# A change to a kernel

A Trainium2 kernel in raw Bass. Each change is traced through the code before it is run; then its result is given, and at the end why.

## The inputs

From the reference program:

~~~python
kernel_name = 'mk_cond_resid_d2_seqx_r2_552d44'
~~~

The reference program's inputs, by name, type and shape:

~~~text
x: float32 [4, 1024, 512]
itok_B_0_15: int32 [4]
itok_B_0_2: int32 [4]
L0_cond_fc1_w: float32 [2048, 512]
L0_cond_fc1_b: float32 [2048]
L0_cond_fc2_w: float32 [384, 2048]
L0_cond_fc2_b: float32 [384]
L0_cond_experts_w: float32 [16, 128, 2048]
L0_cond_experts_b: float32 [16, 128]
L1_cond_W1: float32 [512, 128]
L1_cond_b1: float32 [128]
L1_cond_v: float32 [128]
~~~

## The kernel

This version passes the check below. Parts that the changes do not touch are left out, as marked.

~~~python
import concourse.bass as bass
from concourse import mybir
from contextlib import ExitStack
NB, SEQ, D = 4, 1024, 512
HID, SHARED, PART = 2048, 384, 128
A = 128
P = 128
TT = 512
HC, DC, OC = HID // P, D // P, D // P
CH = SEQ // P
CT = TT // P
NEG = -1.0e30
GROUPS = 4
OUTS = 4
BC = CH // 2
TRI = slice(0, P)
# ... lines 17 to 20 left out
MW = P + 3 * CH + 4
R_FC1, R_FC2, R_B1, R_V, R_EXP = 0, HC, HC + SHARED // P, HC + SHARED // P + 1, HC + SHARED // P + 2
NFIX, NBR = R_EXP, R_EXP + NB
PAIRS = HC // 2
KH = DC // 2
# ... lines 26 to 41 left out
HEAD_SPLITS = [(x, k) for x in (B11, B21, B22, T1, T2, T3, T4) for k in range(KH)]
X_SUMS = [T1, T3, T2, T4]
NX = BLOCKS * KH
A21, B12 = S3, T1
# ... lines 46 to 52 stand in the diff
POST_P = {(0, 2): [("ysum", oc) for oc in range(OC)], (1, 0): [("x1", oc) for oc in range(OC)], (1, 1): [("attn",)],
          (1, 2): [("xn", 0), ("xn", 1)], (2, 0): [("score",), ("xn", 2)], (2, 1): [("xn", 3), ("stats",)],
          (2, 2): [("mT",)], (3, 0): [("bc", 0), ("bc", 1), ("expE",), ("expB",), ("expM",), ("scan",), ("expPW", 0)],
          (3, 1): [("sums",), ("total",)], (3, 2): [("den",)],
          (4, 0): [("rd", 0, BC), ("rd", BC, CH), ("expPW", 1)], (4, 1): [("pool", 0)], (4, 2): [("pool", 1)],
          (5, 0): [("pool", 2)], (5, 1): [("pool", 3)], (5, 2): [("pool", 4)], (6, 0): [("pool", 5)],
          (6, 1): [("pool", 6), ("pool", 7)]}
DENS, DENS_TAIL = [(0, BC), (BC, CH)], [(0, CH)]
POST_U = {1: [("ysum", oc) for oc in range(OC)], 2: [("x1", 0)], 3: [("x1", 1)], 4: [("x1", 2)], 5: [("x1", 3)],
          6: [("attn",)], 7: [("xn", 0), ("xn", 1)], 9: [("xn", 2), ("xn", 3)], 11: [("score",)]}
PREP_U = {0: [("xc", 0), ("xs", 0)], 2: [("xc", 1), ("xs", 1)], 3: [("xc", 2)], 4: [("xc", 3), ("xs", 2)],
          5: [("xc", 4), ("xc", 5)], 6: [("xs", 3)], 7: [("xc", 6)], 8: [("xc", 7), ("xs", 4)], 9: [("xc", 8)],
          10: [("xc", 9), ("xs", 5)], 11: [("xc", 10), ("xs", 6)], 12: [("xc", 11), ("xc", 12)], 13: [("xs", 7)], 14: [("xc", 13)]}
EX_P = [(0, 1), (1, 0), (1, 2), (2, 1)]
# ... lines 67 to 88 stand in the diff
        nonlocal job
        out = []
        for task in tasks:
            out.append((task, job))
            job += task[0] in BANK
        return out
    if kind == "tail":
# ... lines 96 to 105 left out
FIRST, J0 = body("first")
LOOP, J = body("loop")
TAIL, _ = body("tail")
BODIES = {"first": FIRST, "loop": LOOP, "tail": TAIL}
JB, JB_TAIL = 2, 8
assert J % JB == 0 and (J0 + (NB - 1) * J) % JB == 0
# ... lines 112 to 121 stand in the diff
def w2_turn(kind, b, n):
    mine = n // W2R + 1
    return mine - HC // W2R if kind == "first" else b * (UNITS // W2R) + (mine - HC // W2R)
def hs_before(b, n):
    return (b, n - HSR) if n >= HSR else (b, {0: -2, 1: -1, 2: -3}[n])
def build(nc, x, tok_e, tok_t, fc1_w, fc2_w, exp_w, exp_b, W1, biases, out):
# ... lines 128 to 130 left out
    with ctx:
        begins = {}
        def sb(name, shape, dt=f32):
            begins[name] = (nc.sbuf_base + 31) // 32 * 32
            return ctx.enter_context(nc.sbuf_tensor(name, shape, dt))
        def over(host, name, tiles):
            return nc.alloc_sbuf_tensor_at(name, [P, tiles, TT], f32, offset=begins[host])
        def pb(name):
            return ctx.enter_context(nc.psum_tensor(name, [P, 512], f32))
        def sem(name):
            return ctx.enter_context(nc.semaphore(name))
        w1s = nc.dram_tensor("w1s", (PAIRS, P, BLOCKS, 2, W), f32, kind="Internal").ap()
        w2s = nc.dram_tensor("w2s", (HC, P, 2, SHARED), f32, kind="Internal").ap()
        exs = nc.dram_tensor("exs", (NB + 1, HC, P, 2, PART), f32, kind="Internal").ap()
# ... lines 145 to 158 left out
        ident = sb("ident", [P, P])
        ones = sb("ones", [P, P])
        rep = sb("rep", [P, GROUPS, 32])
        K0, KS, KP, KC = (sb(n, [P, MW]) for n in ("K0", "KS", "KP", "KC"))
        kt = sb("kt", [P, MW])
        TM = sb("TM", [P, MW])
# ... lines 165 to 169 left out
        sel = sb("sel", [P, CH])
# ... lines 171 to 175 left out
        DG = sb("DG", [P, CH])
        st = sb("st", [P, 2 * CH + 1])
        t88, m0 = sb("t88", [P, CH]), sb("m0", [P, P])
        mc = sb("mc", [P, 1])
        m8, mT = sb("m8", [P, P]), sb("mT", [P, CH])
        Ef = sb("Ef", [P, CH])
        rd = sb("rd", [P, CH])
        Pf = x1T[:, 0:2, :].rearrange("p a n -> p (a n)")
# ... lines 184 to 194 left out
        groups = E4f[:, :].rearrange("p (c n) -> p c n", n=P + 1)
        xhead = [hst[:, 8 + i, :] for i in range(4)]
        xfull, last_rows = hst[:, 0:CH, :], hst[:, CH:2 * CH, :]
        th = [gb[:, 0, :], exth[:, 1, :]]
# ... lines 199 to 204 stand in the diff
        hp = [hA, hF, jb[0], jb[1]]
        xr_in, xhead_in = [sem(f"xr_in{i}") for i in range(4)], [sem(f"xhead_in{i}") for i in range(4)]
        xres_in = [sem(f"xres_in{i}") for i in range(OC)]
        w1raw_in, w2raw_in = [sem(f"w1raw_in{i}") for i in range(2)], [sem(f"w2raw_in{i}") for i in range(4)]
        w1_in, w1_out = [sem(f"w1_in{g}") for g in range(4)], [sem(f"w1_out{g}") for g in range(4)]
        w2_in, w2_out = [sem(f"w2_in{i}") for i in range(W2R)], [sem(f"w2_out{i}") for i in range(W2R)]
        ex_in, ex_out = sem("ex_in"), [sem(f"ex_out{i}") for i in range(2)]
        bias_in, expb_in, W1_in, type_in = sem("bias_in"), sem("expb_in"), sem("W1_in"), sem("type_in")
        out_put = [sem(f"out_put{i}") for i in range(OUTS)]
        zeros_done = sem("zeros_done")
        const_done, mask_done = sem("const_done"), sem("mask_done")
        gstep = sem("gstep")
        vz_done = sem("vz_done")
        job_done = sem("job_done")
        bank_read = [sem(f"bank_read{i}") for i in range(JB_TAIL)]
        fc1_done, fc2_done = sem("fc1_done"), sem("fc2_done")
        snap_done, add_done, gelu_done = sem("snap_done"), sem("add_done"), sem("gelu_done")
        hshi, hslo = sem("hshi"), sem("hslo")
        w1hi, w1lo, w2hi, w2lo = sem("w1hi"), sem("w1lo"), sem("w2hi"), sem("w2lo")
        exhi, exlo = sem("exhi"), sem("exlo")
        w1sum = sem("w1sum")
        W1hi, W1lo = sem("W1hi"), sem("W1lo")
        xsum, hsum, xhi, xlo, xnhi = sem("xsum"), sem("hsum"), sem("xhi"), sem("xlo"), sem("xnhi")
        b12hi, b12lo, plain_in = sem("b12hi"), sem("b12lo"), sem("plain_in")
        ysum, x1hi, x1lo = sem("ysum"), sem("x1hi"), sem("x1lo")
        chain = sem("chain")
        exp_done = sem("exp_done")
        passed = sem("passed")
        Ehi, Elo = sem("Ehi"), sem("Elo")
        P_in, PWhi, Plo, Wlo = sem("P_in"), sem("PWhi"), sem("Plo"), sem("Wlo")
        reset = sem("reset")
# ... lines 236 to 241 stand in the diff
        def upto(t):
            return t[:, 1:1 + 2 * (P + 1)].rearrange("c (a n) -> c a n", n=P + 1)[:, :, 0:P]
        def short_of(t):
            return t[:, :].rearrange("c (a n) -> c a n", n=P + 3)[:, :, 0:P]
# ... lines 246 to 248 left out
        def wait_used(eng, kind, b, pos):
            eng.wait_ge(bank_read[bank_of(kind, pos)], bank_turn(kind, b, pos) + 1)
# ... lines 251 to 253 left out
        def run(eng, part):
            part("first", 0)
            with eng.Fori(1, NB) as b:
                part("loop", b)
            part("tail", NB)
# ... lines 259 to 278 left out
        def _(sp):
            def x_rows(b, d, t):
                return batch_of(x, b)[:, d * P:(d + 1) * P, t * TT:(t + 1) * TT].rearrange("o p n -> (o p) n")
            def load_x(b, k, j):
                i, t = X_BLOCK_ROWS[j]
                sp.dma_start(xr[j], x_rows((b + 1) % NB, i * KH + k, t)).then_inc(xr_in[j], 16)
# ... lines 285 to 324 left out
            def put_rows(kind, b, tasks):
                if kind == "tail":
                    tasks = [(("pool", c), at(kind, "p", ("pool", c))) for c in SENT]
                for task, pos in tasks:
# ... lines 329 to 332 left out
                    if kind == "tail" and c in SHARED_ROWS:
                        sp.wait_ge(shared_row, SHARED_ROWS.index(c) + 1)
                    elif kind == "tail":
                        sp.wait_ge(bank_read[bank_of(kind, pos)], bank_turn(kind, b, pos) + 1)
# ... lines 337 to 421 left out
            def second_half(kind, b):
                gate(sp, mask_done, b)
                sp.dma_start(ty[:, :], batch_of(tok_t, b).rearrange("(o n) -> o n", o=1).to_broadcast([P, 1])).then_inc(type_in, 16)
                for u in range(HC):
                    n = 14 + u
                    if u in X_LOADS:
                        tiles, split, total = X_LOADS[u]
# ... lines 429 to 484 left out
            for i in range(OUTS):
                sp.wait_ge(out_put[i], 16 * NB * CH // OUTS)
            for i in range(4):
                sp.wait_ge(xr_in[i], 16 * (2 * NB + 1))
                sp.wait_ge(w1_in[i], 16 * ((NB - 1) * PAIRS + 1))
            for i in range(2):
                sp.wait_ge(ex_out[i], 64 * NB)
            sp.wait_ge(ex_in, 16 * (4 * NB + 1))
            for i in range(2):
                sp.wait_ge(w2_in[i], 32 * (HC // W2R + 1 + UNITS // W2R * (NB - 1)))
        @block.gpsimd
        def _(pool):
# ... lines 497 to 506 left out
            def sum_w1(p):
# ... lines 508 to 510 left out
                nc.gpsimd.tensor_tensor(wS[:, 0, :], raw[:, 2, :], raw[:, 3, :], ALU.add).then_inc(w1sum, 1)
# ... lines 512 to 517 left out
            nc.gpsimd.memset(E4[:, 0:CT, :].bitcast(f32), 0.0).then_inc(zeros_done, 1)
            pool.dma_start(bcol[:, 0:NFIX], biases).then_inc(bias_in, 16)
            link(nc.gpsimd.memset(ident[:, :], 0.0))
            mark(ident[:, :], -1, P, 1, equal=True, fill=1.0).then_inc(const_done, 1)
# ... lines 522 to 564 left out
            def row_sums(b):
# ... lines 566 to 570 left out
                nc.gpsimd.tensor_tensor(short_of(FG), short_of(FG), twice(m8), ALU.add).then_inc(den_in, 1)
                nc.gpsimd.tensor_tensor(m0[:, :], s8[:, :], m8[:, :], ALU.add).then_inc(den_in, 1)
# ... lines 573 to 577 left out
                nc.gpsimd.tensor_tensor(m0[:, :], m0[:, :], FG[:, 0:P], ALU.add).then_inc(den_in, 1)
                gate(pool, den_in, b * NIN + (6 - NIN))
                nc.gpsimd.tensor_tensor(m0[:, :], m0[:, :], FG[:, P + 3:2 * P + 3], ALU.add).then_inc(den_in, 1)
# ... lines 581 to 583 left out
            def part(kind, b):
# ... lines 585 to 602 left out
                nc.gpsimd.tensor_tensor(TM[:, :], TM[:, :], K0[:, :], ALU.add).then_inc(mask_done, 1)
                row_sums(b)
                if kind == "tail":
                    for i, c in enumerate(SHARED_ROWS):
                        pool.wait_ge(scaled, i + 1)
                        nc.gpsimd.tensor_tensor(last_rows[:, c, :], last_rows[:, c, :], xfull[:, c, :], ALU.add).then_inc(shared_row, 1)
                    return
                for p in range(PAIRS):
                    for k in range(3):
                        for task, pos in LOOP["p", p, k]:
                            if task[0] == "pool":
                                c = task[1]
                                wait_used(pool, kind, b, pos)
                                nc.gpsimd.tensor_tensor(oo[:, c % OUTS, :], oo[:, c % OUTS, :], xnl[:, c, :].bitcast(f32),
                                                        ALU.add).then_inc(row_sum, 1)
            run(pool, part)
        @block.tensor
        def _(pe):
# ... lines 621 to 624 left out
            def product(kind, b, p, i):
# ... lines 626 to 640 left out
                for k in range(KH):
# ... lines 642 to 644 left out
                    last = three(bank[:, :], w1c[:, w, 0, cols], w1c[:, w, 1, cols], xch[:, x_, k, :], xcl[:, x_, k, :],
                                 k == 0 and i in (P1, P5, P2), k == KH - 1, i not in (P1, P5, P2))
                last.then_inc(fc1_done, 1)
            def plain_pair():
                for i, (w, x_, m) in enumerate(PLAIN):
                    pe.wait_ge(w1lo, PLAIN_W.index(w) + 1)
                    for k in range(KH):
# ... lines 652 to 657 left out
                        last = three(hp[m][:, :], w1c[:, w, 0, cols], w1c[:, w, 1, cols], xh, xl, i < 4 and k == 0, i >= 4 and k == KH - 1)
                    if i > 0:
                        last.then_inc(fc1_done, 1)
# ... lines 661 to 676 left out
            def attn(kind, b, place, tiles, pos):
                t, T = half_of(place, b)
                bank = jb[bank_of(kind, pos)]
                xh, xl = (x1he, x1le) if kind == "tail" else (x1h[t], x1l[t])
                if kind == "first":
                    pe.wait_ge(W1lo, 1)
                for dc in tiles:
                    pe.wait_ge(x1hi, T * OC + (dc + 1))
                    nc.tensor.matmul(bank[:, :], W1h[:, dc, :], xh[:, dc, :], start=dc == 0, stop=False)
                    nc.tensor.matmul(bank[:, :], W1l[:, dc, :], xh[:, dc, :], start=False, stop=False)
                    pe.wait_ge(x1lo, T * OC + (dc + 1))
                    last = nc.tensor.matmul(bank[:, :], W1h[:, dc, :], xl[:, dc, :], start=False, stop=dc == DC - 1)
# ... lines 689 to 696 stand in the diff
                bank = jb[bank_of(kind, pos)]
                t, T = half_of(place, b)
                wait(pe, bank_read[bank_of(kind, pos)], bank_turn(kind, b, pos))
                if task[0] == "xn":
                    c = task[1]
                    if kind == "first" and c == 0:
                        pe.wait_ge(const_done, 1)
                    pe.wait_ge(ysum, T * OC + OC)
                    for i in range(OC):
                        last = nc.tensor.transpose(bank[:, i * P:(i + 1) * P], x1T[:, i, c * P:(c + 1) * P], ident[:, :])
                elif task[0] == "attn":
                    last = attn(kind, b, place, range(DC) if kind != "tail" else [DC - 1], pos)
                elif task[0] == "score":
                    wait_used(pe, kind, b, at(kind, place, ("attn",)))
                    if kind == "first":
                        pe.wait_ge(vz_done, 1)
                    for i in range(CT):
                        last = nc.tensor.matmul(bank[32 * i:32 * i + 32, 0:P], vz[:, t, :], th[t][:, i * P:(i + 1) * P],
                                                start=True, stop=True, tile_position=(0, 32 * i))
                elif task[0] == "stats":
                    pe.wait_ge(chain, b * NCHAIN + (DIAG - NCHAIN))
                    nc.tensor.matmul(bank[:, CH:2 * CH], ones[:, :], DG[:, :], start=True, stop=True)
                    nc.tensor.matmul(bank[:, 0:CH], s8[:, :], sel[:, :], start=True, stop=True)
                    last = nc.tensor.matmul(bank[:, 2 * CH:2 * CH + 1], rep[:, :, :].rearrange("c g k -> c (g k)"),
                                            F8[:, P:P + 1], start=True, stop=True)
# ... lines 722 to 727 stand in the diff
                        c = task[1] * CT + i
                        last = nc.tensor.transpose(bank[:, i * P:(i + 1) * P], mT[:, c:c + 1].to_broadcast([P, P]), ident[:, :])
# ... lines 730 to 735 stand in the diff
                        last = nc.tensor.matmul(bank[:, :], E4[:, c, :], xnl[:, c, :], start=False, stop=(c == CH - 1))
                elif task[0] == "total":
                    pe.wait_ge(den_scan, b * NSCAN)
                    last = nc.tensor.matmul(bank[:, 0:CH], ones[:, :], DG[:, :], start=True, stop=True)
                elif task[0] == "rd":
                    pe.wait_ge(den_done, b * NDEN)
                    last = nc.tensor.matmul(bank[:, 0:CH], m0[:, :], sel[:, :], start=True, stop=True)
                elif task[0] == "pool":
                    c = task[1]
                    if kind != "tail":
                        own_chunk(kind, b, c, pos)
                    if c % BC == 0:
                        pe.wait_ge(Wlo, b * 2 + (c // BC - 1))
                    if c == 0:
                        wait_used(pe, kind, b, at(kind, place, ("sums",)))
                    last = nc.tensor.matmul(bank[:, :], Ws[:, c, :], Bs[:, :], start=False, stop=True)
                last.then_inc(job_done, 1)
# ... lines 753 to 777 left out
                jobs(2)
            def part(kind, b):
                if kind == "tail":
                    for n, oc in LAST_UNITS:
# ... lines 782 to 791 stand in the diff
                        for c in OWN_BEFORE.get(task, []):
                            own_chunk(kind, b, c, at(kind, "p", ("pool", c)))
                        job(kind, b, "p", task, pos)
                    return
# ... lines 796 to 802 left out
            def run_out(part):
                part("first", 0)
                for b in range(1, NB):
                    part("loop", b)
                part("tail", NB)
            pe.wait_ge(zeros_done, 1)
            for i in range(WARM):
                nc.tensor.matmul(yb[0][:, :], E4[:, 0, :], E4[:, 0:CT, :].rearrange("p c n -> p (c n)"), start=True, stop=True)
            run_out(part)
        @block.scalar
        def _(act):
            def hi(out_, in_):
                return nc.scalar.activation(out_, in_, ACT.Copy)
            def split_w1(p, g):
# ... lines 817 to 827 left out
                hi(w1c[:, lo_:hi_, 0, :], raw).then_inc(w1hi, 1)
            def split_plain(w):
                act.wait_ge(plain_in if w in (A11, A21) else w1raw_in[0], 16)
                hi(w1c[:, w, 0, :], w1raw[0][:, w, :]).then_inc(w1hi, 1)
            def split_w2(n):
# ... lines 833 to 837 left out
                hi(w2c[:, slot, 0, :], w2raw[n % 4]).then_inc(w2hi, 1)
            def snap(kind, b, p, i):
                bank, to, order = {P1: (hA, gb[:, 0, :], 1), P5: (hF, hst[:, 2 * p + 1, :], 2), P6: (hA, hst[:, 2 * p, :], 3)}[i]
                if i == P1:
                    if p > 0:
                        act.wait_ge(hslo, units(b, 2 * p - 2, 1, 1))
                    elif kind == "loop":
                        act.wait_ge(job_done, job_of("loop", b - 1, at("loop", "u", ("score",))) + 1)
# ... lines 846 to 850 left out
                hi(to, bank[:, :]).then_inc(snap_done, 1)
# ... lines 852 to 866 left out
            def split_h(b, n, order=None):
# ... lines 868 to 876 left out
                hi(hs[:, n % HSR, 0, :], tile).then_inc(hshi, 1)
            def task_part(kind, b, place, task, pos):
                t, T = half_of(place, b)
                bank = jb[bank_of(kind, pos)]
                if task[0] in ("xn", "attn", "sums"):
                    act.wait_ge(job_done, job_of(kind, b, pos) + 1)
                if task[0] == "xc":
# ... lines 884 to 889 left out
                    hi(xch[:, x_, k, :], xr[X_TILE[x_]]).then_inc(xhi, 1)
                elif task[0] == "ex":
# ... lines 892 to 896 left out
                    hi(Ph[:, 4 * (k % 2):4 * (k % 2) + 4, :].rearrange("p c n -> p (c n)"), exr).then_inc(exhi, 1)
                elif task[0] == "W1":
                    act.wait_ge(W1_in, 16)
                    hi(W1h[:, :, :].rearrange("p c a -> p (c a)"), W1raw).then_inc(W1hi, 1)
                elif task[0] == "x1":
                    oc = task[1]
                    act.wait_ge(ysum, T * OC + (oc + 1))
                    if oc == 0 and kind == "first":
                        act.wait_ge(w2lo, HC)
                    if oc == 0 and kind == "loop" and place == "u":
                        wait_used(act, kind, b, at(kind, "p", ("pool", CH - 1)))
                    if oc == 0 and kind == "tail":
                        act.wait_ge(hslo, units(b, 0))
                    hi((x1he if kind == "tail" else x1h[t])[:, oc, :], x1T[:, oc, :]).then_inc(x1hi, 1)
                elif task[0] == "xn":
                    last = hi(xnh[:, t * CT + task[1], :], bank[:, :])
                    if place == "u":
                        act.wait_ge(hslo, units(b, HC + task[1], 1, 1))
# ... lines 915 to 921 stand in the diff
                    if t == 0:
                        act.wait_ge(hslo, units(b, HC - 2, 1, 1))
                    nc.scalar.activation(th[t], bank[:, :], ACT.Tanh, bias=bcol[:, R_B1:R_B1 + 1]
                                         ).then_inc(bank_read[bank_of(kind, pos)], 1)
                elif task[0] == "expE":
                    act.wait_ge(chain, b * NCHAIN + (EF - NCHAIN))
                    nc.scalar.activation(Ef[:, :], Ef[:, :], ACT.Exp).then_inc(exp_done, 1)
                    act.wait_ge(exp_done, b * 5 - 4)
                    hi(groups[:, :, 0:32 * (GROUPS - 1):32], Ef[:, :].unsqueeze(2).to_broadcast([P, CH, GROUPS - 1])).then_inc(Ehi, 1)
# ... lines 931 to 943 left out
                elif task[0] == "expG":
                    exp_runs(b)
                elif task[0] == "expO":
                    exp_own(b)
                elif task[0] == "expPW":
                    exp_P(b, task[1])
                    exp_W(kind, b, place, task[1])
# ... lines 951 to 957 stand in the diff
                    split_PW(kind, b, task[1], task[0] == "hiW")
                elif task[0] == "sums":
                    hi(Bs[:, :], bank[:, :]).then_inc(sumhi, 1)
                elif task[0] == "row":
                    c = task[1]
                    place_of = at(kind, "p", ("pool", c))
                    act.wait_ge(rd_done, (b - 1) * len(DENS) + 1)
                    act.wait_ge(job_done, job_of(kind, b, place_of) + 1)
                    nc.scalar.activation(last_rows[:, c, :], jb[bank_of(kind, place_of)][:, :], ACT.Copy, scale=rd[:, c:c + 1]
                                         ).then_inc(scaled, 1)
            def exp_seen(b):
                act.wait_ge(chain, b * NCHAIN)
                nc.scalar.activation(t88[:, :], t88[:, :], ACT.Exp).then_inc(den_exp, 1)
            def exp_terms(b):
                act.wait_ge(den_in, b * NIN + (1 - NIN))
                nc.scalar.activation(upto(FS), upto(FS), ACT.Exp).then_inc(den_exp, 1)
            def exp_decay(b):
                act.wait_ge(den_in, b * NIN + (2 - NIN))
                nc.scalar.activation(decay[:, :, :], decay[:, :, :], ACT.Exp).then_inc(den_exp, 1)
            def exp_runs(b):
                act.wait_ge(den_in, b * NIN + (3 - NIN))
                nc.scalar.activation(FG[:, 0:P], FG[:, 0:P], ACT.Exp, bias=TM[:, NS:NS + 1]).then_inc(den_exp, 1)
                nc.scalar.activation(FG[:, P + 3:2 * P + 3], FG[:, P + 3:2 * P + 3], ACT.Exp, bias=TM[:, NP_:NP_ + 1]).then_inc(den_exp, 1)
            def exp_own(b):
# ... lines 982 to 987 stand in the diff
                nc.scalar.activation(Pf[:, half], Pf[:, half], ACT.Exp).then_inc(exp_done, 1)
            def exp_W(kind, b, place, h):
                half = slice(h * TT, (h + 1) * TT)
                wait_used(act, kind, b, at(kind, place, ("bc", h)))
                nc.scalar.activation(Wf[:, half], Wf[:, half], ACT.Exp).then_inc(exp_done, 1)
            def split_PW(kind, b, h, i):
                half, cs = slice(h * TT, (h + 1) * TT), slice(h * BC, (h + 1) * BC)
                act.wait_ge(ex_out[h], b * 64 if kind == "tail" else b * 64 + 64)
                act.wait_ge(exlo, b * 4 if kind == "tail" else b * 4 + 4)
                if kind == "tail":
                    act.wait_ge(ex_in, b * 64 + 16)
                part_, full = ((Ph, Pf), (Ws, Wf))[i]
                act.wait_ge(exp_done, b * 5 + (2 * h + i - 3))
                hi(part_[:, cs, :].rearrange("p c n -> p (c n)"), full[:, half]).then_inc(PWhi, 1)
            def step(kind, b, p):
# ... lines 1003 to 1005 left out
                if kind == "first" and p == 0:
                    return
                early = kind == "first" and p == 1
# ... lines 1009 to 1031 left out
                if kind == "first" and not early:
# ... lines 1033 to 1043 left out
                    split_h(b, 2 * p)
                split_h(b, 2 * p + 1)
                if kind == "first":
                    split_w1(p + 1, 2)
                    split_w1(p + 1, 3)
# ... lines 1049 to 1054 stand in the diff
                for p in range(PAIRS):
                    step(kind, b, p)
                for u in range(HC):
                    split_h(b, HC + u)
                    for task, pos in BODIES[kind]["u", u, 0]:
                        task_part(kind, b, "u", task, pos)
            def split_head(x_, k):
# ... lines 1062 to 1066 left out
                hi(xch[:, x_, k, :], src[HEAD_TILE[x_]]).then_inc(xhi, 1)
            def split_b12(k):
                src, landed = (xr, xr_in) if k == 0 else (xhead, xhead_in)
                act.wait_ge(landed[1], 16)
                hi(b12h[:, k, :], src[1]).then_inc(b12hi, 1)
# ... lines 1072 to 1096 left out
        def _(dve):
            def lo(out_, in_, hi_):
                return nc.vector.tensor_tensor(out_, in_, hi_.bitcast(f32), ALU.subtract)
            def task_part(kind, b, place, task, pos):
# ... lines 1101 to 1103 left out
                if task[0] in ("score", "stats", "mT", "bc", "total", "rd", "pool"):
                    dve.wait_ge(job_done, job_of(kind, b, pos) + 1)
# ... lines 1106 to 1126 left out
                elif task[0] == "ysum":
                    oc = task[1]
                    bias = (bcol[:, R_FC2 + oc:R_FC2 + oc + 1] if oc < OC - 1 else
                            bcol[:, bass.ds(b + (R_EXP + (0 if place == "u" else -1)), 1)])
                    if kind == "first":
                        dve.wait_ge(expb_in, 16 * NB)
# ... lines 1133 to 1135 left out
                    nc.vector.scalar_tensor_tensor(x1T[:, oc, :], yb[oc][:, :], bias, x1T[:, oc, :],
                                                   ALU.add, ALU.add).then_inc(ysum, 1)
                elif task[0] == "x1":
# ... lines 1139 to 1142 left out
                    xh, xl = (x1he, x1le) if kind == "tail" else (x1h[t], x1l[t])
                    lo(xl[:, oc, :], x1T[:, oc, :], xh[:, oc, :]).then_inc(x1lo, 1)
                elif task[0] == "xn":
                    c = t * CT + task[1]
                    dve.wait_ge(xnhi, T * CT + (task[1] + 1))
                    lo(xnl[:, c, :], bank[:, :], xnh[:, c, :]).then_inc(used, 1)
                elif task[0] == "score":
                    if t == 0:
                        nc.vector.tensor_copy(s8a[:, :], bank[:, 0:P]).then_inc(used, 1)
                    else:
                        nc.vector.tensor_tensor(s8[:, :], bank[:, 0:P], s8a[:, :], ALU.add).then_inc(used, 1)
                        wait_used(dve, kind, b, pos)
                        maxima(b)
                elif task[0] == "stats":
                    nc.vector.tensor_copy(st[:, :], bank[:, 0:2 * CH + 1]).then_inc(used, 1)
                    wait_used(dve, kind, b, pos)
                    row_maxima(b)
# ... lines 1160 to 1170 stand in the diff
                        Wf[:, half].rearrange("p (c n) -> p c n", c=CT), bank[:, :].rearrange("p (c n) -> p c n", c=CT),
                        st[:, 2 * CH:2 * CH + 1], cross.unsqueeze(2).to_broadcast([P, CT, P]), ALU.add, ALU.add
                    ).then_inc(used, 1)
                elif task[0] == "expE":
# ... lines 1175 to 1179 left out
                elif task[0] == "loP":
                    split_P(b, task[1])
                elif task[0] == "loW":
                    split_W(b, task[1])
                elif task[0] == "sums":
                    dve.wait_ge(sumhi, b)
                    lo(Bs[32:64, :], bank[32:64, :], Bs[32:64, :]).then_inc(used, 1)
                elif task[0] == "scan":
                    dve.wait_ge(den_exp, b * NEXP + (3 - NEXP))
                    nc.vector.tensor_tensor_scan(FS[:, 1:P + 1], decay[:, 0, :], FS[:, 1:P + 1], 0.0, ALU.mult, ALU.add
                                                 ).then_inc(den_scan, 1)
                    nc.vector.tensor_tensor_scan(FS[:, 2 * P + 1:P + 1:-1], decay[:, 1, ::-1], FS[:, 2 * P + 1:P + 1:-1], 0.0,
                                                 ALU.mult, ALU.add).then_inc(den_scan, 1)
                    dve.wait_ge(den_scan, b * NSCAN + (1 - NSCAN))
                    nc.vector.tensor_scalar(DG[:, :], sel[:, :], FS[:, P:P + 1], None, ALU.mult).then_inc(den_scan, 1)
# ... lines 1195 to 1199 left out
                elif task[0] == "den":
# ... lines 1201 to 1203 left out
                    nc.vector.scalar_tensor_tensor(m0[:, :], s8a[:, :], Q8[:, :], m0[:, :], ALU.mult, ALU.add).then_inc(den_done, 1)
                elif task[0] == "rd":
                    cs = slice(task[1], task[2])
                    nc.vector.tensor_tensor(rd[:, cs], bank[:, cs], TM[:, CNT][:, cs], ALU.mult).then_inc(used, 1)
                    wait_used(dve, kind, b, pos)
                    nc.vector.reciprocal(rd[:, cs], rd[:, cs]).then_inc(rd_done, 1)
                elif task[0] == "pool":
                    c = task[1]
                    if c >= OUTS and kind != "tail":
                        dve.wait_ge(out_put[c % OUTS], b * (16 * CH // OUTS) + 16 * (c // OUTS - CH // OUTS))
                    dens = DENS_TAIL if kind == "tail" else DENS
                    firsts = [first for first, _ in dens]
                    if c in firsts:
                        dve.wait_ge(rd_done, b * len(DENS) + (firsts.index(c) + 1 - len(DENS)))
# ... lines 1218 to 1230 stand in the diff
                lo(Pl[:, cs, :].rearrange("p c n -> p (c n)"), Pf[:, half], Ph[:, cs, :].rearrange("p c n -> p (c n)")
                   ).then_inc(Plo, 1)
            def split_W(b, h):
                half, cs = slice(h * TT, (h + 1) * TT), slice(h * BC, (h + 1) * BC)
# ... lines 1235 to 1246 left out
            def link(ins, b, number):
                ins.then_inc(chain, 1)
                dve.wait_ge(chain, b * NCHAIN + (number - NCHAIN))
            def maxima(b):
                wait(dve, reset, b * 2 - 2)
                link(nc.vector.tensor_tensor_scan(F8[:, 1:P + 1], s8[:, :], s8[:, :], NEG, ALU.max, ALU.max), b, 1)
                nc.vector.tensor_scalar(DG[:, :], sel[:, :], F8[:, P:P + 1], None, ALU.mult).then_inc(chain, 1)
                nc.vector.tensor_tensor_scan(G8[:, P - 1::-1], s8[:, P - 1::-1], s8[:, P - 1::-1], NEG, ALU.max, ALU.max
                                             ).then_inc(chain, 1)
                dve.wait_ge(mask_done, b)
# ... lines 1257 to 1259 left out
                nc.vector.scalar_tensor_tensor(m0[:, :], F8[:, 0:P], TM[:, NS:NS + 1], m0[:, :], ALU.add, ALU.max
                                               ).then_inc(chain, 1)
            def row_maxima(b):
                link(nc.vector.tensor_tensor(t88[:, :], st[:, CH:2 * CH], TM[:, SEEN], ALU.add), b, 7)
                link(nc.vector.reduce_max(mc[:, :], t88[:, :], AX.X), b, 8)
                nc.vector.tensor_scalar(m8[:, :], m0[:, :], mc[:, :], -1.0, ALU.max, ALU.mult).then_inc(chain, 1)
                nc.vector.tensor_tensor(Ef[:, :], st[:, 0:CH], st[:, CH:2 * CH], ALU.subtract).then_inc(chain, 1)
                nc.vector.tensor_scalar(t88[:, :], t88[:, :], mc[:, :], None, ALU.subtract).then_inc(chain, 1)
# ... lines 1268 to 1276 left out
            def add(b, p, order):
# ... lines 1278 to 1280 left out
                nc.vector.tensor_tensor(tile, bank[:, :], tile, ALU.add).then_inc(add_done, 1)
# ... lines 1282 to 1334 left out
            def sum_w1(p):
                raw = w1raw[p % 2]
                dve.wait_ge(w1raw_in[p % 2], 16 * (p // 2 + 1))
                nc.vector.tensor_tensor(wS[:, 0, :], raw[:, 2, :], raw[:, 3, :], ALU.add).then_inc(w1sum, 1)
# ... lines 1339 to 1425 left out
~~~

## The check

Each version is built for the chip and then run in the instruction-level simulator with its race detector on. The run must end, and the outputs must be finite and agree with the reference within bounds. A version can fail by a data race, a semaphore race, a deadlock, NaN or inf, wrong values, a read of memory that it has not written, or a refusal by the build. The simulator fills memory that was never written with NaN and refuses most reads of bytes that still belong to an earlier tile.

## Change 1, to the kernel above

~~~diff
--- before.py
+++ after.py
@@ -46,7 +46,8 @@
 PLAIN = [(A11, B11, 0), (A21, B11, 1), (A11, B12, 2), (A21, B12, 3), (A12, B21, 0), (A22, B21, 1), (A12, B22, 2), (A22, B22, 3)]
 PLAIN_W = [A11, A21, A12, A22]
 UNITS = 2 * HC
-WARM, FILLS = 8, 5
+WARM = 8
+FILLS_BEFORE = {("stats",): 3, ("bc", 0): 4}
 W2R = 4
 HSR = 3
 BANK = {"xn", "attn", "score", "stats", "mT", "bc", "sums", "total", "rd", "pool"}
@@ -67,22 +68,24 @@
 EX_FIRST = [(2, 1), (3, 1), (4, 1), (5, 1)]
 FIRST_P = {(6, 0): [("W1",)]}
 X_LOADS = {5: ((0, 1), 3, 2), 7: ((3,), 4, 3), 8: ((2,), 6, 3)}
+TAIL_BANKS = [0, 1, 2, 3, 4, 5, 6, 7, 0, 1, 6, 6, 2, 5, 7, 0, 1, 3, 4, 6]
 LAST_UNITS = [(-2, 0), (-2, 1), (-1, 0), (-1, 1), (-2, 2), (-1, 2), (-2, 3), (-1, 3)]
 TAIL_ORDER = [("ysum", oc) for oc in range(OC)] + [("x1", oc) for oc in range(OC)] + [
-    ("xn", 0), ("xn", 1), ("attn",), ("xn", 2), ("xn", 3), ("score",), ("stats",), ("expE",), ("mT",), ("bc", 0), ("bc", 1),
+    ("xn", 0), ("xn", 1), ("attn",), ("xn", 2), ("xn", 3), ("score",), ("stats",), ("expE",), ("bc", 0), ("bc", 1),
     ("expPW", 0), ("scan",), ("sums",), ("total",), ("expPW", 1), ("den",), ("rd", 0, CH)] + [("pool", c) for c in range(CH)]
-OWN_BEFORE = {("rd", 0, CH): range(BC), ("pool", BC): range(BC, CH)}
-SHARED_ROWS = (1, 3)
-SENT = (0, 2, 1, 4, 3, 5, 6, 7)
+OWN_BEFORE = {("rd", 0, CH): range(2), ("pool", 0): [2], ("pool", 3): [3], ("pool", BC): range(BC, CH)}
+SHARED_ROWS = (5,)
+SENT = (0, 1, 2, 3, 4, 6, 5, 7)
 TAIL_ACT = [("x1", oc) for oc in range(OC)] + [
     ("xn", 0), ("xn", 1), ("attn",), ("xn", 2), ("xn", 3), ("full", 0), ("full", 1), ("expE",), ("expS",), ("expF",), ("expD",),
-    ("full", 2), ("expG",), ("expP", 0), ("hiP", 0), ("expW", 0), ("hiW", 0), ("full", 3), ("expO",), ("sums",),
-    ("expP", 1), ("hiP", 1), ("expW", 1), ("hiW", 1)] + [("row", c) for c in SHARED_ROWS]
+    ("expP", 0), ("hiP", 0), ("expG",), ("expO",), ("expW", 0), ("hiW", 0), ("sums",), ("expP", 1), ("hiP", 1),
+    ("full", 2), ("full", 3), ("expW", 1), ("hiW", 1)] + [("row", c) for c in SHARED_ROWS]
 TAIL_DVE = [("ysum", 0), ("ysum", 1), ("x1", 0), ("ysum", 2), ("x1", 1), ("ysum", 3), ("x1", 2), ("x1", 3), ("xn", 0),
-            ("xn", 1), ("score",), ("stats",), ("mT",), ("xn", 2), ("expE",), ("bc", 0), ("xn", 3), ("scan",), ("loP", 0), ("loW", 0),
-            ("bc", 1), ("total",), ("sums",), ("den",), ("loP", 1), ("rd", 0, CH)] + [("pool", c) for c in range(BC)] + [
-            ("loW", 1)] + [("pool", c) for c in range(BC, CH)]
-FULL_BEFORE = {("bc", 0): 1, ("bc", 1): 2, ("total",): 3, ("rd", 0, CH): 4}
+            ("xn", 1), ("score",), ("stats",), ("xn", 2), ("expE",), ("bc", 0), ("bc", 1), ("xn", 3), ("scan",), ("loP", 0),
+            ("loW", 0), ("total",), ("den",), ("sums",), ("rd", 0, CH), ("pool", 0), ("loP", 1), ("pool", 1), ("pool", 2),
+            ("pool", 3), ("loW", 1)] + [("pool", c) for c in range(BC, CH)]
+FULL_BEFORE = {("bc", 1): 1, ("sums",): 2}
+FULL_BEFORE_OWN = {5: 3, 6: 4}
 def body(kind):
     rows, job = {}, 0
     def numbered(tasks):
@@ -112,10 +115,11 @@
 def job_of(kind, b, pos):
     return pos if kind == "first" else b * J + (J0 - J + pos)
 def bank_of(kind, pos):
-    return pos % JB_TAIL if kind == "tail" else (pos if kind == "first" else J0 + pos) % JB
+    return TAIL_BANKS[pos] if kind == "tail" else (pos if kind == "first" else J0 + pos) % JB
 def bank_turn(kind, b, pos):
     if kind == "tail":
-        return pos // JB_TAIL + ((J0 + (NB - 1) * J) // JB if pos % JB_TAIL < JB else 0)
+        bank = TAIL_BANKS[pos]
+        return TAIL_BANKS[:pos].count(bank) + ((J0 + (NB - 1) * J) // JB if bank < JB else 0)
     return pos // JB if kind == "first" else b * (J // JB) + ((J0 + pos) // JB - J // JB)
 def at(kind, place, task):
     return next(pos for (where, _, _), tasks in BODIES[kind].items() for k, pos in tasks if where == place and k == task)
@@ -199,6 +203,8 @@
         x1h, x1l = [xnh[:, :CT, :], xnh[:, CT:, :]], [xnl[:, :CT, :], xnl[:, CT:, :]]
         x1e = nc.alloc_sbuf_tensor_at("x1e", [P, 2, OC, TT], f32r, offset=begins["hst"] + CH * TT * 4)
         x1he, x1le = x1e[:, 0, :, :], x1e[:, 1, :, :]
+        eye_r = nc.alloc_sbuf_tensor_at("eye_r", [P, P], f32r, offset=begins["KS"])
+        own_mask = nc.alloc_sbuf_tensor_at("own_mask", [P, P], f32r, offset=begins["KP"])
         yb = [pb(f"y{i}") for i in range(OC)]
         hA, hF = pb("hA"), pb("hF")
         jb = [pb(f"j{i}") for i in range(JB)] + [hA, hF] + yb
@@ -236,6 +242,7 @@
         den_in, den_exp, den_scan, den_done = sem("den_in"), sem("den_exp"), sem("den_scan"), sem("den_done")
         sumhi = sem("sumhi")
         scaled, shared_row = sem("scaled"), sem("shared_row")
+        eye_done, masked = sem("eye_done"), sem("masked")
         rd_done, row_sum, xfull_done = sem("rd_done"), sem("row_sum"), sem("xfull_done")
         NCHAIN, DIAG, BOTH, MAX, EF = 11, 2, 3, 9, 10
         NIN, NEXP, NSCAN, NDEN = 7, 7, 3, 2
@@ -689,8 +696,19 @@
                 return last
             def own_chunk(kind, b, c, pos):
                 wait(pe, bank_read[bank_of(kind, pos)], bank_turn(kind, b, pos))
+                if kind == "tail":
+                    if c in FULL_BEFORE_OWN:
+                        pe.wait_ge(xfull_done, FULL_BEFORE_OWN[c])
+                    if c == 3:
+                        pe.wait_ge(exp_done, b * 5 - 1)
                 pe.wait_ge(Plo, b * 2 + (c // BC - 1))
                 three(jb[bank_of(kind, pos)][:, :], Ph[:, c, :], Pl[:, c, :], xnh[:, c, :], xnl[:, c, :], True, False)
+            def mask_chunks(kind, b, h):
+                pos = at(kind, "p", ("bc", h))
+                wait_used(pe, kind, b, pos)
+                pe.wait_ge(eye_done, 2)
+                nc.tensor.matmul(jb[bank_of(kind, pos)][:, :], eye_r[:, :], own_mask[:, :].unsqueeze(1).to_broadcast([P, CT, P]),
+                                 start=False, stop=True, skip_group_check=True).then_inc(masked, 1)
             def job(kind, b, place, task, pos):
                 if task[0] not in BANK:
                     return
@@ -722,6 +740,12 @@
                 elif task[0] == "mT":
                     pe.wait_ge(chain, b * NCHAIN + (MAX - NCHAIN))
                     last = nc.tensor.matmul(bank[:, 0:CH], m8[:, :], sel[:, :], start=True, stop=True)
+                elif task[0] == "bc" and kind == "tail":
+                    pe.wait_ge(chain, b * NCHAIN + (MAX - NCHAIN))
+                    for i in range(CT):
+                        c = task[1] * CT + i
+                        last = nc.tensor.matmul(bank[:, i * P:(i + 1) * P], sel[:, c:c + 1].to_broadcast([P, P]), m8[:, :],
+                                                start=True, stop=True)
                 elif task[0] == "bc":
                     wait_used(pe, kind, b, at(kind, place, ("mT",)))
                     for i in range(CT):
@@ -730,6 +754,8 @@
                 elif task[0] == "sums":
                     pe.wait_ge(Elo, b)
                     for c in range(CH):
+                        if kind == "tail" and c in (0, 2):
+                            mask_chunks(kind, b, c // 2)
                         if c >= CT:
                             wait_used(pe, kind, b, at(kind, place, ("xn", c - CT)))
                         nc.tensor.matmul(bank[:, :], E4[:, c, :], xnh[:, c, :], start=(c == 0), stop=False)
@@ -782,10 +808,9 @@
                         fc2(kind, b, n, oc)
                     attn(kind, b, "p", range(DC - 1), at(kind, "p", ("attn",)))
                     for task, pos in TAIL["p", 0, 0]:
-                        if task[0] == "mT":
-                            idle = jb[bank_of(kind, at(kind, "p", ("bc", 1)))]
-                            pe.wait_ge(xfull_done, FULL_BEFORE["bc", 1])
-                            for i in range(FILLS):
+                        if task in FILLS_BEFORE:
+                            idle = jb[bank_of(kind, at(kind, "p", ("bc", 0)))]
+                            for i in range(FILLS_BEFORE[task]):
                                 nc.tensor.matmul(idle[:, :], W1h[:, 0, :], x1he[:, 0, :], start=True, stop=True)
                         if task in FULL_BEFORE:
                             pe.wait_ge(xfull_done, FULL_BEFORE[task])
@@ -915,7 +940,7 @@
                         last = hi(xfull[:, task[1], :], bank[:, :])
                     last.then_inc(xnhi, 1)
                 elif task[0] == "full":
-                    wait_used(act, kind, b, at(kind, "p", ("xn", task[1])))
+                    act.wait_ge(job_done, job_of(kind, b, at(kind, "p", ("xn", task[1]))) + 1)
                     hi(xfull[:, t * CT + task[1], :], jb[bank_of(kind, at(kind, "p", ("xn", task[1])))][:, :]
                        ).then_inc(xfull_done, 1)
                 elif task[0] == "attn":
@@ -951,7 +976,7 @@
                     split_PW(kind, b, task[1], 0)
                     split_PW(kind, b, task[1], 1)
                 elif task[0] == "expP":
-                    exp_P(b, task[1])
+                    exp_P_bank(kind, b, task[1])
                 elif task[0] == "expW":
                     exp_W(kind, b, place, task[1])
                 elif task[0] in ("hiP", "hiW"):
@@ -982,6 +1007,13 @@
                 act.wait_ge(den_in, b * NIN + (4 - NIN))
                 nc.scalar.activation(m0[:, :], m0[:, :], ACT.Exp, bias=TM[:, NC:NC + 1]).then_inc(den_exp, 1)
                 nc.scalar.activation(s8a[:, :], m8[:, :], ACT.Exp, bias=mc[:, :]).then_inc(den_exp, 1)
+            def exp_P_bank(kind, b, h):
+                act.wait_ge(masked, h + 1)
+                bank = jb[bank_of(kind, at(kind, "p", ("bc", h)))]
+                for i in range(CT):
+                    c = h * CT + i
+                    last = nc.scalar.activation(Pf[:, c * P:(c + 1) * P], bank[:, i * P:(i + 1) * P], ACT.Exp, bias=st[:, c:c + 1])
+                last.then_inc(exp_done, 1)
             def exp_P(b, h):
                 half = slice(h * TT, (h + 1) * TT)
                 act.wait_ge(P_in, b * 2 + (h - 1))
@@ -1049,6 +1081,9 @@
                 tasks(2)
             def part(kind, b):
                 if kind == "tail":
+                    act.wait_ge(mask_done, b)
+                    hi(eye_r[:, :], ident[:, :]).then_inc(eye_done, 1)
+                    hi(own_mask[:, :], TM[:, TRI]).then_inc(eye_done, 1)
                     for task in TAIL_ACT:
                         task_part(kind, b, "p", task, at(kind, "p", task) if task in TAIL_ORDER else 0)
                     return
@@ -1160,11 +1195,8 @@
                 elif task[0] == "mT":
                     nc.vector.tensor_copy(mT[:, :], bank[:, 0:CH]).then_inc(used, 1)
                 elif task[0] == "bc":
-                    for i in range(CT):
-                        c = task[1] * CT + i
-                        last = nc.vector.scalar_tensor_tensor(Pf[:, c * P:(c + 1) * P], bank[:, i * P:(i + 1) * P], st[:, c:c + 1],
-                                                              TM[:, TRI], ALU.add, ALU.add)
-                    last.then_inc(P_in, 1)
+                    if kind != "tail":
+                        logits_P(bank, task[1])
                     half = slice(task[1] * TT, (task[1] + 1) * TT)
                     cross = TM[:, P + task[1] * CT:P + (task[1] + 1) * CT]
                     nc.vector.scalar_tensor_tensor(
@@ -1218,13 +1250,19 @@
                     if kind == "tail":
                         if c in SHARED_ROWS:
                             return
-                        if c == 0:
-                            dve.wait_ge(xfull_done, CT)
+                        if c >= BC:
+                            dve.wait_ge(xfull_done, c - BC + 1)
                         nc.vector.scalar_tensor_tensor(last_rows[:, c, :], bank[:, :], rd[:, c:c + 1], xfull[:, c, :],
                                                        ALU.mult, ALU.add).then_inc(used, 1)
                         return
                     nc.vector.scalar_tensor_tensor(oo[:, c % OUTS, :], bank[:, :], rd[:, c:c + 1], xnh[:, c, :].bitcast(f32),
                                                    ALU.mult, ALU.add).then_inc(used, 1)
+            def logits_P(bank, h):
+                for i in range(CT):
+                    c = h * CT + i
+                    last = nc.vector.scalar_tensor_tensor(Pf[:, c * P:(c + 1) * P], bank[:, i * P:(i + 1) * P], st[:, c:c + 1],
+                                                          TM[:, TRI], ALU.add, ALU.add)
+                last.then_inc(P_in, 1)
             def split_P(b, h):
                 half, cs = slice(h * TT, (h + 1) * TT), slice(h * BC, (h + 1) * BC)
                 dve.wait_ge(PWhi, b * 4 + (2 * h - 3))
~~~

### Trace

1. The hunks in order.
   - Constants: `FILLS` becomes `FILLS_BEFORE`.
   - Tables: `TAIL_BANKS` and `FULL_BEFORE_OWN` are added; `TAIL_ORDER` drops `mT`; `OWN_BEFORE`, `SHARED_ROWS`, `SENT`, `TAIL_ACT`, `TAIL_DVE` and `FULL_BEFORE` change.
   - `bank_of`/`bank_turn` read the table.
   - `eye_r` and `own_mask` (f32r, [128,128]) lie over `KS` and `KP`; semaphores `eye_done` and `masked` are new.
   - PE: `own_chunk` gains waits, `mask_chunks` is new, the tail `bc` uses matmuls of `m8`, `sums` calls `mask_chunks`, and the fills move.
   - ACT: `full` waits on `job_done`; `exp_P_bank` reads PSUM; two copies open the tail.
   - DVE: the tail `bc` skips `logits_P`; the wait of `pool` on `xfull_done` changes.

2. Bank map. Tail jobs by position: xn0=0, xn1=1, attn=2, xn2=3, xn3=4, score=5, stats=6, bc0=7, bc1=8, sums=9, total=10, rd=11, pool0..7=12..19. That makes 20 jobs and 20 table entries. Banks: bc0 on 7, bc1 on 0, sums on 1, total and rd on 6, pools on 2,5,7,0,1,3,4,6.

3. Do the turns match the increments? bc1: base+1, met by xn0's `used`. total: 1, met by stats. rd: 2, met by total. pool3: base+2, met by xn0 and bc1. pool7: 3, met by stats, total and rd. SP waits for turn+1: pool7 needs 4 and its own DVE read supplies it. The counts agree.

4. `full` no longer waits for the DVE's `used`, so does a bank get overwritten under ACT's read? Bank 0 is rewritten by bc1 after `FULL_BEFORE` 1, bank 1 by sums after 2, bank 3 by own chunk 5 after 3, bank 4 by chunk 6 after 4. No write overtakes a read. ACT `full` and DVE `lo` may both read one bank with nothing between them. The Trainium skill (PSUM) says that collides on silicon even for two reads. `full` 2 and 3 come late, but `full` 0 has only queue distance. It changes no bytes in a simulator that treats reads as compatible, so it stays a possible fault.

5. Second readers of the bc banks: does own chunk 2 (bank 7) overtake `exp_P_bank(0)`? It waits for `Plo` at 2b-1. That comes from `loP` 0, which follows `hiP` 0, which waits `exp_done` 5b-3. Closed. Chunk 3 (bank 0) waits 5b-1. With expE, P0, W0, P1, W1 at 5b-4 to 5b, that is P1 finished.

6. Fills: three before stats and four before bc0 go into bank 7, which is `yb[3]`. xn0 already waited for `ysum` T*OC+4, so the last read of that bank is over. Their operand `x1he[:,0,:]` shares bytes with `last_rows[0]`. DVE writes that row only after pool0's `job_done`, and pool0 is later on PE.

7. New names: `hi(eye_r[:, :], ident[:, :])` and the `own_mask` copy write before `eye_done` 2, and PE waits for 2. ACT first waits `mask_done` 4, which Pool reaches after the final add into `TM`. The readers of `KS` and `KP` are in omitted lines ahead of that add; nothing printed reads them later. 512 bytes fit inside 156*4=624. f32r outputs of ACT feed the f32r matmul with both operands alike.

8. Deadlock? ACT `expP` 0 waits `masked` 1. PE gives it inside sums after `Elo`, bc0's `used` and xfull 2. ACT did full 0, full 1 and expE earlier, and DVE reaches bc0 and bc1 before xn3. `expP` 1 needs `masked` 2, given at c=2, before sums' waits for xn. PE's own chunk 3 needs P1, which does not need pool0. DVE places loP 1 after pool0, and own chunk 4 comes after pool3. No cycle appears in the printed lines.

9. Rows: DVE pool4, pool6 and pool7 wait xfull_done 1, 3 and 4 and read `xfull[4]`, `xfull[6]` and `xfull[7]`. Rows 0..3 were written in the last `u` place before `xnhi`, which DVE waited on. For row 5, Pool waits `scaled`, and the PE wait for xfull 3 stands ahead of pool5. Ordered.

10. Values of bc: `sel[:, c:c+1]` broadcast as lhsT against `m8` gives out[m,n] = sum_k sel[k,c]*m8[k,n]. The old route, `mT[n,c]` transposed, gives the same. The DVE read into `Wf` before the mask is therefore right.

11. The mask is added afterwards: `start=False, stop=True, skip_group_check=True` over all 512 columns. Are all 512 written bits set by then? The four bc matmuls each use `start=True, stop=True` on 128 columns of the one bank. By the Trainium skill (PSUM), a matmul with first_mm clears the bits of the whole 2 KiB bank on the quadrants it writes, then sets only its own columns.
    - i=0: bits set on 0..127.
    - i=1: all cleared, then 128..255 set.
    - i=2: 256..383 only.
    - i=3: 384..511 only.
    The data of 0..383 stay, which is why the `Wf` read is right, but their bits are clear.

12. Then `mask_chunks(0)` overwrites 0..383 with `own_mask` alone and adds only on 384..511. `masked` rises, and `exp_P_bank` computes exp(mask + st) for c=0,1,2 instead of exp(m8 + mask + st). Only c=3 is right. Bank 0 for h=1 behaves likewise: 4,5,6 wrong, 7 right. No PE write between restores the bits: sums is on bank 1.

13. Size of the effect: `m8` is the negated row maximum, and the denominator `m0` still carries it. The own-chunk weights of six chunks miss that factor while `Wf` and `rd` keep it. The numbers stay finite unless scores are huge, and masked entries still go to 0. Only the last batch suffers, but its pooled rows shift relative to the normalisation; the error vanishes only where maxima are near 0.

14. Weighing: slots, semaphores and overlays close. The shared read of step 4 is only possible and alters no data. The cleared bits of step 11 occur on every schedule. The forecast is a run that ends with finite but wrong values in the last batch.

Verdict before the run: it gives wrong values (chance of passing: 24 in 100).

### Result

The version failed with a data race.

~~~text
PsumBankConflict: PSUM bank conflict (core 0): Activation READ(j0) and the earlier DVE READ(j0) both use PSUM bank 6, partitions 0-31, and nothing orders them: the earlier instruction is DVE instruction #652 and engine Activation is only synchronized with DVE instructions through #651.
Prior Instruction I-9123 : DVE TensorTensor wait:S[xnhi]>=29 out=[dt.float32r@xnl_set+2048:[[4096, 128], [1, 512]]] in=[dt.float32@j0_set:[[512, 128], [1, 512]], dt.float32@xnh_set+2048:[[4096, 128], [1, 512]]] op=AluOpType.subtract  update:S[bank_read0]++1
Current Instruction I-7942 : ACT Activation wait:S[job_done]>=91 out=[dt.float32@hst_set+2048:[[8192, 128], [1, 512]]] in=[dt.float32@j0_set:[[512, 128], [1, 512]], 0, 1, 0] func=ActivationFunctionType.Copy  update:S[xfull_done]++1
~~~

## Trying a fix

Step 4 found the reported fault: the ACT Copy (`full` 0, I-7942) waits only `job_done` 91, while DVE's `lo` subtract (I-9123, waiting `xnhi` 29) reads the same `j0`. A wait on `bank_read0`, which that subtract increments, must return. Step 11's cleared bits need a cure too: the mask is now written whole before `m8` is added.

~~~diff
--- before.py
+++ after.py
@@ -708,6 +708,12 @@
                 wait_used(pe, kind, b, pos)
                 pe.wait_ge(eye_done, 2)
-                nc.tensor.matmul(jb[bank_of(kind, pos)][:, :], eye_r[:, :], own_mask[:, :].unsqueeze(1).to_broadcast([P, CT, P]),
-                                 start=False, stop=True, skip_group_check=True).then_inc(masked, 1)
+                bank = jb[bank_of(kind, pos)]
+                nc.tensor.matmul(bank[:, :], eye_r[:, :], own_mask[:, :].unsqueeze(1).to_broadcast([P, CT, P]),
+                                 start=True, stop=True)
+                for i in range(CT):
+                    c = h * CT + i
+                    last = nc.tensor.matmul(bank[:, i * P:(i + 1) * P], sel[:, c:c + 1].to_broadcast([P, P]), m8[:, :],
+                                            start=False, stop=True, skip_group_check=True)
+                last.then_inc(masked, 1)
             def job(kind, b, place, task, pos):
                 if task[0] not in BANK:
@@ -941,5 +947,5 @@
                     last.then_inc(xnhi, 1)
                 elif task[0] == "full":
-                    act.wait_ge(job_done, job_of(kind, b, at(kind, "p", ("xn", task[1]))) + 1)
+                    wait_used(act, kind, b, at(kind, "p", ("xn", task[1])))
                     hi(xfull[:, t * CT + task[1], :], jb[bank_of(kind, at(kind, "p", ("xn", task[1])))][:, :]
                        ).then_inc(xfull_done, 1)
~~~

All four `full` copies now follow DVE's subtract of their bank; DVE reaches xn 0 and 1 before `score` and xn 2 and 3 before `scan`, so no cycle forms. The mask matmul sets the bits of all 512 columns and four matmuls add `m8` once each, after DVE's `Wf` read. The risks are an omitted late write to `m8`, a collision in an omitted line, or an objection to the accumulation. These look smaller than the cures. Chance of passing: 73 in 100.

The patched version passed the check.

The run confirms a cure for the bank conflict: `full` waits for DVE's read again and loses that overlap, which for `full` 2 and 3 was already excluded. The `m8` hunk keeps the mask in PSUM but repeats four matmuls per half; `skip_group_check` moves to them. No run tested that hunk alone, so wrong values without it are not proven, and the patched version was not run on a chip.

## Why change 1 failed

The deciding rule is the Trainium skill's (PSUM): two engines on one bank and quadrant collide, reads against reads included. Before the change, `wait_used` put ACT's copy after the DVE read.

A chip can be harmed: if the reads overlap, the skill gives `PSUM_COLLISION` and mostly wrong data for colliding reads. Whether they overlap in this kernel is not run.

The trace in hindsight. Step 4 found the pair and even cited the rule, then set it aside: "It changes no bytes in a simulator that treats reads as compatible". That compatibility was assumed; a race detector needs missing order, not changed bytes. Step 14's "alters no data" also contradicts the skill. The printed removal of `wait_used`, with no ACT wait on a DVE read between `xn` 0 and `full` 0, was enough.

Step 4 was loose on `full` 2 and 3: they were ordered, because `sums` waits for all four `xn` reads before the `job_done` that ACT awaits. `full` 1 was likely exposed like `full` 0.

The second fault, steps 11 and 12, follows from the skill: each `start=True` clears the whole bank's bits, so the mask overwrites 384 of 512 columns. The failing run stopped first, so its values are not known. The patched version lacks it: the mask matmul with `start=True` writes all 512 columns, and the `m8` matmuls then add with `start=False`.

To carry over. When a wait for another engine's PSUM read is replaced by a wait for the producer, look for any other path that orders the two readers of that bank; two unordered reads by ACT and DVE in one bank and quadrant already count as a conflict.
